# A change to a kernel

A Trainium2 kernel in Tile for eight cores. Each change is traced through the code before it is run; then its result is given, and at the end why.

## The inputs

From the reference program:

~~~python
kernel_name = 'mk_prb_d2_jaxref_r8_a4b85e'
~~~

The reference program's inputs, by name, type and shape, before any split over the cores:

~~~text
L0_attn_x: bfloat16 [32, 256, 128]
L0_attn_Wq: bfloat16 [128, 128]
L0_attn_Wk: bfloat16 [128, 128]
L0_attn_Wv: bfloat16 [128, 128]
L0_attn_Wo: bfloat16 [128, 128]
L0_attn_bo: bfloat16 [128]
L0_ffn_W_qkv: bfloat16 [128, 384]
L0_ffn_b_qkv: bfloat16 [384]
L0_ffn_W_gate: bfloat16 [128, 8]
L0_ffn_b_gate: bfloat16 [8]
L0_ffn_W_experts: bfloat16 [8, 128, 128]
L0_ffn_b_experts: bfloat16 [8, 128]
L1_attn_w_qkv: bfloat16 [384, 128]
L1_attn_w_out: bfloat16 [128, 128]
L1_ffn_w_gate: bfloat16 [352, 128]
L1_ffn_w_up: bfloat16 [352, 128]
L1_ffn_w_down: bfloat16 [128, 352]
~~~

## The kernel

This version passes the check below.

~~~python
import numpy as np
from concourse import mybir
import concourse.bass as bass
from concourse.masks import make_identity
F32 = mybir.dt.float32
F16 = mybir.dt.float16
BF = mybir.dt.bfloat16
I32 = mybir.dt.int32
A = mybir.AluOpType
AF = mybir.ActivationFunctionType
AX = mybir.AxisListType
HA, HK, HB, HG, HD = 8.30552932, 1.00422505, -0.36296846, 0.32713824, -1.89198251
FS = 2.0 ** 15
LN_FS = float(np.log(FS))
FMAX = float(FS * (1 - np.arccos(0.999) / np.pi) ** 16)
FMIN = float(FS * (1 - np.arccos(-0.999) / np.pi) ** 16)
GUARD = 1e-5
SLIM = 9.0
W8 = ("core_a", "core_b", "hbm")
def input_shard_spec():
    return {"L0_attn_x": (W8, None, None)}
def kernel(tc, ins, outs):
    nc = tc.nc
    V, S, P, T, SY = nc.vector, nc.scalar, nc.gpsimd, nc.tensor, nc.sync
    out = outs[0]
    from contextlib import ExitStack
    with ExitStack() as st:
        cst = st.enter_context(tc.tile_pool(name="cst", bufs=1))
        wk = st.enter_context(tc.tile_pool(name="wk", bufs=2))
        sc = st.enter_context(tc.tile_pool(name="sc", bufs=2, space=bass.MemoryType.PSUM))
        pop = st.enter_context(tc.tile_pool(name="pop", bufs=2, space=bass.MemoryType.PSUM))
        ms = st.enter_context(tc.tile_pool(name="ms", bufs=2, space=bass.MemoryType.PSUM))
        def ctile(shape, dt, name):
            return cst.tile(shape, dt, name=name)
        def SCT():
            return sc.tile([128, 1024], F32, name="sct")
        def MST(dt=F32):
            return ms.tile([128, 512 if dt == F32 else 1024], dt, name="mst")
        x = ctile([128, 4, 2, 128], BF, "x")
        xin = ins["L0_attn_x"]
        wqkv = ctile([128, 384], BF, "wqkv")
        wsq = ctile([128, 4, 128], BF, "wsq")
        bq = ctile([128, 2], BF, "bq")
        brow = ctile([1, 128 + 8 + 128], BF, "brow")
        wgate = ctile([128, 8], BF, "wgate")
        wexp = ctile([128, 8, 128], BF, "wexp")
        bexp = ctile([8, 128], BF, "bexp")
        w1 = ctile([128, 3, 128], BF, "w1")
        w1o = ctile([128, 128], BF, "w1o")
        wf = ctile([128, 1120], BF, "wf")
        V.memset(wf[:], 0.0)
        SY.dma_start(out=x[:, 0], in_=xin[0].rearrange("(p t) d -> p t d", t=2))
        S.dma_start(out=wqkv[:], in_=ins["L0_ffn_W_qkv"][:, :])
        S.dma_start(out=bq[:], in_=ins["L0_ffn_b_qkv"][0:256].rearrange("(a p) -> p a", p=128))
        SY.dma_start(out=x[:, 1], in_=xin[1].rearrange("(p t) d -> p t d", t=2))
        SY.dma_start(out=brow[:, 0:128], in_=ins["L0_ffn_b_qkv"][256:384].rearrange("(o n) -> o n", o=1))
        for i, n in enumerate(("L0_attn_Wq", "L0_attn_Wk", "L0_attn_Wv", "L0_attn_Wo")):
            (S, SY)[i % 2].dma_start(out=wsq[:, i], in_=ins[n][:, :])
        for b in (2, 3):
            SY.dma_start(out=x[:, b], in_=xin[b].rearrange("(p t) d -> p t d", t=2))
        SY.dma_start(out=wgate[:], in_=ins["L0_ffn_W_gate"][:, :])
        SY.dma_start(out=brow[:, 128:136], in_=ins["L0_ffn_b_gate"][:].rearrange("(o n) -> o n", o=1))
        SY.dma_start(out=brow[:, 136:264], in_=ins["L0_attn_bo"][:].rearrange("(o n) -> o n", o=1))
        SY.dma_start(out=wexp[:], in_=ins["L0_ffn_W_experts"][:, :, :].rearrange("e d f -> d e f"))
        SY.dma_start(out=bexp[:], in_=ins["L0_ffn_b_experts"][:, :])
        SY.dma_start(out=w1[:], in_=ins["L1_attn_w_qkv"][:, :].rearrange("(a p) d -> p a d", p=128))
        SY.dma_start(out=w1o[:], in_=ins["L1_attn_w_out"][:, :])
        for i, n in enumerate(("L1_ffn_w_gate", "L1_ffn_w_up")):
            SY.dma_start(out=wf[:, 384 * i:384 * i + 256].rearrange("p (a d) -> p a d", a=2),
                         in_=ins[n][0:256, :].rearrange("(a p) d -> p a d", p=128))
            SY.dma_start(out=wf[0:96, 384 * i + 256:384 * i + 384], in_=ins[n][256:352, :])
        SY.dma_start(out=wf[:, 768:1120], in_=ins["L1_ffn_w_down"][:, :])
        ET = mybir.EngineType
        LE = "natural_log_exp_and_others"
        order = st.enter_context(ExitStack())
        order.enter_context(tc.manual_schedule(engines={ET.Activation, ET.DVE}))
        S.preload_act_table_set(LE)
        idf = ctile([128, 128], F32, "idf")
        make_identity(nc, idf[:])
        id16 = ctile([128, 128], F16, "id16")
        V.tensor_copy(id16[:], idf[:])
        idb = ctile([128, 128], BF, "idb")
        V.tensor_copy(idb[:], idf[:])
        eps5 = ctile([128, 1], F32, "eps5")
        V.memset(eps5[:], 1e-5)
        tiny = ctile([128, 1], F32, "tiny")
        V.memset(tiny[:], 1e-12)
        idL = ctile([128, 128], F16, "idL")
        V.tensor_scalar(idL[:], idf[:], HA / HB, None, A.mult)
        idU = ctile([128, 128], F16, "idU")
        V.tensor_scalar(idU[:], idf[:], HD / HB, None, A.mult)
        one16 = ctile([16, 128], BF, "one16")
        V.memset(one16[:], 1.0)
        nhalf = ctile([128, 2], F32, "nhalf")
        P.memset(nhalf[:], -0.5)
        mk = ctile([128, 4], F32, "mk")
        V.tensor_reduce(mk[:], idf[:].rearrange("p (g j d) -> p j g d", g=4, j=4), AX.XY, A.add)
        ones = ctile([1, 128], F16, "ones")
        V.memset(ones[:], 1.0)
        wT = ctile([128, 4, 128], BF, "wT")
        pt = MST(BF)
        for i in range(4):
            T.transpose(pt[:, 128 * i:128 * i + 128], wsq[:, i], idb[:])
        V.tensor_copy(wT[:], pt[:, 0:512])
        wvv = ctile([128, 256], BF, "wvv")
        V.tensor_copy(wvv[:, 0:128], wT[:, 2])
        V.tensor_copy(wvv[:, 128:256], wqkv[:, 256:384])
        def ln_stats(src, tagp):
            n = len(src)
            bs = wk.tile([128, n, 6], F32, name="bs" + tagp)
            mv = wk.tile([128, n, 2], F32, name="mv" + tagp)
            for i in range(n):
                V.bn_stats(bs[:, i], src[i])
            for i in range(n):
                V.bn_aggr(mv[:, i], bs[:, i])
            return mv
        sqb = ctile([128, 1], F32, "sqb")
        V.memset(sqb[:], 0.5 + GUARD)
        hkb = ctile([128, 1], F32, "hkb")
        V.memset(hkb[:], HK)
        hgb = ctile([128, 1], F32, "hgb")
        V.memset(hgb[:], HG + LN_FS)
        xnT = ctile([128, 8, 128], F16, "xnT")
        xnL = ctile([128, 8, 128], F16, "xnL")
        qk = ctile([128, 4, 1024], F16, "qk")
        qhi = ctile([128, 4, 4, 256], F16, "qhi")
        qlo = ctile([128, 4, 4, 256], F16, "qlo")
        ks = ctile([128, 4, 256], F16, "ks")
        qs = ctile([128, 4, 4, 256], F16, "qs")
        vv = ctile([128, 8, 2, 16, 9], F16, "vv")
        P.memset(vv[:, :, :, :, 8:9], 1.0)
        bqs = ctile([128, 2], F32, "bqs")
        V.tensor_copy(bqs[:], bq[:])
        V.tensor_scalar(bqs[:, 0:1], bqs[:, 0:1], float(8 ** -0.5), None, A.mult)
        hs = ctile([128, 16], BF, "hs")
        hsf = ctile([128, 16], F32, "hsf")
        V.tensor_reduce(hsf[:], idf[:].rearrange("p (h d) -> p h d", d=8), AX.X, A.add)
        V.tensor_copy(hs[:], hsf[:])
        qkm = ctile([16, 4, 2], F32, "qkm")
        def pA(b):
            xs = [x[:, b, 0], x[:, b, 1]]
            mv = ln_stats(xs, "a")
            rs = wk.tile([128, 2], F32, name="rsa")
            S.activation(rs[:], mv[:, :, 1], AF.Ln, bias=eps5[:], scale=1.0)
            S.activation(rs[:], rs[:], AF.Exp, scale=-0.5)
            xh = wk.tile([128, 2, 2, 128], F16, name="xh", tag="C")
            for i in range(2):
                V.tensor_scalar(xh[:, 0, i], xs[i], mv[:, i, 0:1], rs[:, i:i + 1], A.subtract, A.mult)
            xf = wk.tile([128, 2, 128], F32, name="xf", tag="D")
            for i in range(2):
                V.tensor_scalar(xf[:, i], xs[i], mv[:, i, 0:1], rs[:, i:i + 1], A.subtract, A.mult)
            V.tensor_tensor(xh[:, 1], xf[:], xh[:, 0], A.subtract)
            for hl, dst in ((0, xnT), (1, xnL)):
                pt = MST(F16)
                for i in range(2):
                    T.transpose(pt[:, 128 * i:][:, 0:128], xh[:, hl, i], id16[:])
                V.tensor_copy(dst[:, 2 * b:2 * b + 2].rearrange("p i t -> p (i t)"), pt[:, 0:256])
        def pB(b):
            pq = MST()
            rhs = xnT[:, 2 * b:2 * b + 2].rearrange("p t d -> p (t d)")
            T.matmul(pq[:, 0:256], wqkv[:, 0:128], rhs, start=True, stop=True)
            T.matmul(pq[:, 256:512], wqkv[:, 128:256], rhs, start=True, stop=True)
            qe = wk.tile([128, 256], F16, name="qe")
            V.tensor_scalar(qe[:], pq[:, 0:256], float(8 ** -0.5), bqs[:, 0:1], A.mult, A.add)
            for j in range(4):
                V.tensor_scalar(qs[:, j, b], qe[:], mk[:, j:j + 1], None, A.mult)
            V.tensor_scalar(ks[:, b], pq[:, 256:512], bqs[:, 1:2], None, A.add)
            pv_ = MST()
            for t in range(2):
                T.matmul(pv_[:, 256 * t:256 * t + 256], xnT[:, 2 * b + t], wvv[:], start=True, stop=False)
                T.matmul(pv_[:, 256 * t + 128:256 * t + 256], ones[:], brow[:, 0:128], start=False, stop=True)
            V.tensor_copy(vv[:, 2 * b:2 * b + 2, :, :, 0:8].rearrange("p t a h d -> p (t a) h d"), pv_[:].rearrange("p (ta h d) -> p ta h d", h=16, d=8))
            sq2 = wk.tile([128, 2, 256], BF, name="sq2", tag="E")
            P.tensor_tensor(sq2[:, 0], qe[:], qe[:], A.mult)
            P.tensor_tensor(sq2[:, 1], ks[:, b], ks[:, b], A.mult)
            pn = MST()
            T.matmul(pn[0:16, :], hs[:], sq2[:].rearrange("p a t -> p (a t)"), start=True, stop=True)
            V.tensor_reduce(qkm[:, b], pn[0:16, :].rearrange("p (a t) -> p a t", a=2), AX.X, A.max)
        pqs, h16s = {}, {}
        def pCa(b):
            pq = MST()
            for t in range(2):
                T.matmul(pq[:, 256 * t:256 * t + 256], xnT[:, 2 * b + t], wT[:, 0:2].rearrange("p a d -> p (a d)"), start=True, stop=False)
                T.matmul(pq[:, 256 * t:256 * t + 256], xnL[:, 2 * b + t], wT[:, 0:2].rearrange("p a d -> p (a d)"), start=False, stop=True)
            sq = wk.tile([128, 512], F32, name="sq", tag="A")
            S.activation(sq[:], pq[:], AF.Square)
            n2 = wk.tile([128, 64], F32, name="n2")
            V.tensor_reduce(n2[:], sq[:].rearrange("p (h d) -> p h d", d=8), AX.X, A.add)
            V.tensor_scalar(n2[:], n2[:], 1e-12, None, A.max)
            pqs[b] = (pq, n2)
        def pCb(b):
            pq, n2 = pqs[b]
            S.activation(n2[:], n2[:], AF.Ln)
            S.activation(n2[:], n2[:], AF.Exp, scale=-0.5)
            qh = wk.tile([128, 64, 8], F32, name="qh", tag="B")
            V.tensor_tensor(qh[:], pq[:].rearrange("p (h d) -> p h d", d=8), n2[:].unsqueeze(2).broadcast_to([128, 64, 8]), A.mult)
            h16 = wk.tile([128, 2, 512], F16, name="h16", tag="C")
            qf = qh[:].rearrange("p h d -> p (h d)")
            V.tensor_copy(h16[:, 0], qf)
            V.tensor_tensor(h16[:, 1], qf, h16[:, 0], A.subtract)
            pt = MST(F16)
            for hl in range(2):
                for a in range(2):
                    for t in range(2):
                        T.transpose(pt[:, 128 * (4 * hl + 2 * a + t):][:, 0:128], h16[:, hl, 256 * t + 128 * a:256 * t + 128 * a + 128], id16[:])
            h16s[b] = pt
        def pCc(b):
            S.copy(qk[:, b], h16s[b][:])
            for j in range(4):
                V.tensor_scalar(qhi[:, j, b], qk[:, b, 0:256], mk[:, j:j + 1], None, A.mult)
                V.tensor_scalar(qlo[:, j, b], qk[:, b, 512:768], mk[:, j:j + 1], None, A.mult)
        pA(0)
        pB(0)
        pA(1)
        u = ctile([128, 2, 8, 1024], F32, "u")
        heads = [(g0 + e, j) for j in range(4) for g0 in (0, 2) for e in range(2)]
        def cscore(pst, ui, b, full):
            for kt in range(2):
                kk = slice(256 + 128 * kt, 256 + 128 * kt + 128)
                kl = slice(768 + 128 * kt, 768 + 128 * kt + 128)
                for term in range(3 if full else 1):
                    for e in range(2):
                        g, j = heads[2 * ui + e]
                        r = slice(32 * g, 32 * g + 32)
                        T.matmul(pst[:, 512 * e + 256 * kt:][:, 0:256], qk[r, b, kl if term == 1 else kk],
                                 (qlo if term == 2 else qhi)[r, j, b],
                                 start=full and term == 0, stop=(term == 2) if full else kt == 1, tile_position=(32 * g, 0))
        def sqrt_pass(b):
            for ui in range(8):
                pst = SCT()
                cscore(pst, ui, b, True)
                S.activation(u[:, b % 2, ui], pst[:], AF.Sqrt, bias=sqb[:], scale=-0.5)
        res = ctile([128, 4, 2, 128], BF, "res")
        epsd = float(1e-6 * FS)
        sc128 = float(128 ** -0.5)
        x1s = ctile([128, 2, 2, 128], F32, "x1s")
        xTs = ctile([128, 2, 512], F16, "xTs")
        tvs = ctile([128, 2, 512], F16, "tvs")
        pTs = ctile([128, 2, 512], F16, "pTs")
        os16 = ctile([128, 8, 128], F16, "os16")
        def pv(po, b, a, ui, Pt):
            for e in range(2):
                g, j = heads[2 * ui + e]
                h = 4 * g + j
                for t in range(2):
                    for kt in range(2):
                        T.matmul(po[:, t, h], Pt[:, 512 * e + 256 * kt + 128 * t:][:, 0:128], vv[:, 2 * b + kt, a, h],
                                 start=(kt == 0), stop=(kt == 1))
        def soft(b, hooks={}):
            po = pop.tile([128, 2, 16, 9], F32, name="po")
            for ui in range(8):
                pst = SCT()
                for kt in range(2):
                    for e in range(2):
                        g, j = heads[2 * ui + e]
                        r = slice(32 * g, 32 * g + 32)
                        T.matmul(pst[:, 512 * e + 256 * kt:][:, 0:256], ks[r, b, 128 * kt:128 * kt + 128], qs[r, j, b],
                                 start=True, stop=True, tile_position=(32 * g, 0))
                p4 = wk.tile([128, 1024], F16, name="p4", tag="B")
                S.activation(p4[:], pst[:], AF.Exp)
                pv(po, b, 1, ui, p4)
                for f in hooks.get(ui, ()):
                    f()
            rd = wk.tile([128, 2, 16], F32, name="rds")
            V.reciprocal(rd[:], po[:, :, :, 8])
            for t in range(2):
                V.tensor_tensor(os16[:, 2 * b + t].rearrange("p (h d) -> p h d", d=8), po[:, t, :, 0:8], rd[:, t].unsqueeze(2).broadcast_to([128, 16, 8]), A.mult)
        def cexp(po, b, ui, ul):
            u16, L = ul
            pst = SCT()
            for e in range(2):
                es = slice(512 * e, 512 * e + 512)
                T.matmul(pst[:, es], idU[:], u16[:, es], start=True, stop=False)
                T.matmul(pst[:, es], idL[:], L[:, es], start=False, stop=False)
            cscore(pst, ui, b, False)
            p4 = wk.tile([128, 1024], F16, name="p4", tag="B")
            S.activation(p4[:], pst[:], AF.Exp, bias=hgb[:], scale=HB)
            V.tensor_scalar(p4[:], p4[:], FMIN, FMAX, A.max, A.min)
            pv(po, b, 0, ui, p4)
        def cos(b, hooks={}):
            po = pop.tile([128, 2, 16, 9], F32, name="po")
            prev = []
            for ui in range(8):
                uu = u[:, b % 2, ui]
                u16 = wk.tile([128, 1024], F16, name="u16")
                P.tensor_copy(u16[:], uu)
                L = wk.tile([128, 1024], F16, name="L", tag="A")
                S.activation(L[:], uu, AF.Ln, bias=hkb[:], scale=-1.0)
                if prev:
                    cexp(po, b, ui - 1, prev)
                prev = (u16, L)
                for f in hooks.get(ui, ()):
                    f()
            cexp(po, b, 7, prev)
            return po
        def fix(b):
            for t in range(2):
                V.copy_predicated(os16[:, 2 * b + t], flag[:].broadcast_to([128, 128]), oslow[:, 2 * b + t])
        def l1a(b, po):
            x1 = x1s[:, b % 2]
            for t in range(2):
                i = 2 * b + t
                rd = wk.tile([128, 16], F32, name="rd")
                V.tensor_scalar(rd[:], po[:, t, :, 8], epsd, None, A.add)
                V.reciprocal(rd[:], rd[:])
                oc = wk.tile([128, 16, 8], F16, name="oc")
                V.tensor_tensor(oc[:], po[:, t, :, 0:8], rd[:].unsqueeze(2).broadcast_to([128, 16, 8]), A.mult)
                pt = MST(F16)
                T.transpose(pt[:, 0:128], oc[:].rearrange("p h d -> p (h d)"), id16[:])
                oT = wk.tile([128, 128], F16, name="oT")
                V.tensor_copy(oT[:], pt[:, 0:128])
                px = MST()
                T.matmul(px[:, 0:128], oT[:], wT[:, 3], start=True, stop=False)
                T.matmul(px[:, 0:128], ones[:], brow[:, 136:264], start=False, stop=False)
                T.matmul(px[:, 0:128], cT[:, i], bexp[:], start=False, stop=False)
                T.matmul(px[:, 0:128], idb[:], x[:, b, t], start=False, stop=False)
                T.matmul(px[:, 0:128], id16[:], os16[:, i], start=False, stop=False)
                for e in range(8):
                    T.matmul(px[:, 0:128], id16[:], ysc[:, i, e], start=False, stop=(e == 7))
                V.tensor_copy(x1[:, t], px[:, 0:128])
            mv = ln_stats([x1[:, 0], x1[:, 1]], "b")
            rs = wk.tile([128, 2], F32, name="rsb")
            P.tensor_scalar(rs[:], mv[:, :, 1], 1e-5, None, A.add)
            P.tensor_tensor(rs[:], rs[:], nhalf[:, 0:2], A.pow)
            x2 = wk.tile([128, 2, 128], F32, name="x2", tag="D")
            x216 = wk.tile([128, 2, 128], F16, name="x216")
            for t in range(2):
                V.tensor_scalar(x2[:, t], x1[:, t], mv[:, t, 0:1], rs[:, t:t + 1], A.subtract, A.mult)
            V.tensor_copy(x216[:], x2[:])
            xq = wk.tile([128, 2, 128], F16, name="xq")
            quant(x2[:].rearrange("p t (n s) -> p (t n) s", s=16), xq[:].rearrange("p t (n s) -> p (t n) s", s=16), 16, "x", V)
            pt = MST(F16)
            for t in range(2):
                T.transpose(pt[:, 128 * t:128 * t + 128], x216[:, t], id16[:])
                T.transpose(pt[:, 256 + 128 * t:256 + 128 * t + 128], xq[:, t], id16[:])
            xT = xTs[:, b % 2]
            V.tensor_copy(xT, pt[:, 0:512])
            pa = MST()
            T.matmul(pa[:, 0:256], Gm[:], xT[:, 0:256], start=True, stop=True)
            for t in range(2):
                T.matmul(pa[:, 256 + 128 * t:256 + 128 * t + 128], xT[:, 128 * t:128 * t + 128], Wvo[:], start=True, stop=True)
            tv = tvs[:, b % 2]
            V.tensor_copy(tv, pa[:])
            pS = MST()
            for t in range(2):
                T.matmul(pS[:, 256 * t:256 * t + 256], tv[:, 128 * t:128 * t + 128], xT[:, 0:256], start=True, stop=False)
                T.matmul(pS[:, 256 * t:256 * t + 256], idb[:], cm[:, t], start=False, stop=True)
            nm = wk.tile([128, 2], F32, name="nm")
            V.tensor_reduce(nm[:], pS[:].rearrange("p (t k) -> p t k", t=2), AX.X, A.max)
            V.tensor_scalar(nm[:], nm[:], -sc128, None, A.mult)
            pSs[b] = (pS, nm)
        pSs = {}
        def l1b(b):
            pS, nm = pSs[b]
            rsum = wk.tile([128, 2], F32, name="rsum")
            pr = wk.tile([128, 2, 256], F16, name="pr", tag="C")
            for t in range(2):
                S.activation(pr[:, t], pS[:, 256 * t:256 * t + 256], AF.Exp, bias=nm[:, t:t + 1], scale=sc128, accum_out=rsum[:, t:t + 1])
            V.reciprocal(rsum[:], rsum[:])
            dg = wk.tile([128, 2, 128], F16, name="dg")
            for t in range(2):
                V.tensor_scalar(dg[:, t], id16[:], rsum[:, t:t + 1], None, A.mult)
            pp = MST()
            for t in range(2):
                for kt in range(2):
                    T.matmul(pp[:, 256 * t + 128 * kt:][:, 0:128], pr[:, t, 128 * kt:128 * kt + 128], dg[:, t], start=True, stop=True)
            V.tensor_copy(pTs[:, b % 2], pp[:])
        gus = {}
        hhs = ctile([128, 2, 2, 352], F32, "hhs")
        def f1(b):
            xT = xTs[:, b % 2]
            for t in range(2):
                pst = SCT()
                T.matmul(pst[:, 0:352], xT[:, 256 + 128 * t:256 + 128 * t + 128], wgu[:, 0], start=True, stop=True)
                T.matmul(pst[:, 512:864], xT[:, 256 + 128 * t:256 + 128 * t + 128], wgu[:, 1], start=True, stop=True)
                hh = hhs[:, b % 2, t]
                S.activation(hh, pst[:, 0:352], AF.Tanh, scale=0.5)
                V.scalar_tensor_tensor(hh, hh, 1.0, pst[:, 0:352], A.add, A.mult)
                V.tensor_tensor(hh, hh, pst[:, 512:864], A.mult)
        def f2(b):
            tv, pT, x1 = tvs[:, b % 2], pTs[:, b % 2], x1s[:, b % 2]
            for t in range(2):
                hh = hhs[:, b % 2, t]
                hq = wk.tile([128, 352], F16, name="hq")
                quant(hh.rearrange("p (n s) -> p n s", s=16), hq[:].rearrange("p (n s) -> p n s", s=16), 22, "h", V if b == 3 and t == 0 else P)
                pt = MST(F16)
                for a in range(3):
                    n = 128 if a < 2 else 96
                    T.transpose(pt[0:n, 128 * a:128 * a + 128], hq[:, 128 * a:128 * a + n], id16[:])
                hT = wk.tile([128, 3, 128], F16, name="hT")
                V.tensor_copy(hT[:, 0:2], pt[:, 0:256].rearrange("p (a t) -> p a t", a=2))
                V.tensor_copy(hT[0:96, 2], pt[0:96, 256:384])
                pf = MST()
                for kt in range(2):
                    T.matmul(pf[:, 0:128], pT[:, 256 * t + 128 * kt:][:, 0:128], tv[:, 256 + 128 * kt:256 + 128 * kt + 128], start=(kt == 0), stop=False)
                for a in range(3):
                    n = 128 if a < 2 else 96
                    T.matmul(pf[:, 0:128], hT[0:n, a], wdn[0:n, a], start=False, stop=(a == 2))
                V.tensor_tensor(res[:, b, t], pf[:, 0:128], x1[:, t], A.add)
        order.close()
        order.enter_context(tc.manual_schedule(engines={ET.Activation}))
        soft(0, {0: [lambda: pCa(0)], 1: [lambda: pB(1)], 2: [lambda: pCb(0)], 3: [lambda: pA(2)], 5: [lambda: pCc(0)]})
        soft(1, {0: [lambda: pCa(1)], 1: [lambda: pB(2)], 2: [lambda: pCb(1)], 3: [lambda: pA(3)], 5: [lambda: pCc(1)]})
        soft(2, {0: [lambda: pCa(2)], 1: [lambda: pB(3)], 2: [lambda: pCb(2)], 5: [lambda: pCc(2)]})
        soft(3, {0: [lambda: pCa(3)], 2: [lambda: pCb(3)], 5: [lambda: pCc(3)]})
        pg = MST()
        lg = ctile([128, 8, 8], F32, "lg")
        for i in range(8):
            T.matmul(pg[:, 8 * i:8 * i + 8], xnT[:, i], wgate[:], start=True, stop=False)
            T.matmul(pg[:, 8 * i:8 * i + 8], xnL[:, i], wgate[:], start=False, stop=False)
            T.matmul(pg[:, 8 * i:8 * i + 8], ones[:], brow[:, 128:136], start=False, stop=True)
        V.tensor_copy(lg[:].rearrange("p i e -> p (i e)"), pg[:, 0:64])
        m8 = ctile([128, 8, 8], F32, "m8")
        rp = ctile([128, 8, 8], F32, "rp")
        for i in range(8):
            V.max(m8[:, i], lg[:, i])
        ex = ctile([128, 8, 8], F32, "ex")
        V.tensor_tensor(ex[:], lg[:], m8[:, :, 0:1].broadcast_to([128, 8, 8]), A.subtract)
        S.activation(ex[:], ex[:], AF.Exp)
        gs = ctile([128, 8], F32, "gs")
        V.tensor_reduce(gs[:], ex[:], AX.X, A.add)
        V.reciprocal(gs[:], gs[:])
        ix = ctile([128, 8, 8], mybir.dt.uint32, "ix")
        for i in range(8):
            V.max_index(ix[:, i], m8[:, i], lg[:, i])
        ixf = ctile([128, 8, 8], F32, "ixf")
        V.tensor_copy(ixf[:], ix[:])
        io = ctile([128, 8], F32, "io")
        P.iota(io[:], pattern=[[1, 8]], base=0, channel_multiplier=0, allow_small_or_imprecise_dtypes=True)
        rp2 = ctile([128, 8, 8], F32, "rp2")
        iob = io[:].unsqueeze(1).broadcast_to([128, 8, 8])
        V.tensor_tensor(rp[:], ixf[:, :, 0:1].broadcast_to([128, 8, 8]), iob, A.is_equal)
        V.tensor_tensor(rp2[:], ixf[:, :, 1:2].broadcast_to([128, 8, 8]), iob, A.is_equal)
        V.tensor_tensor(rp[:], rp[:], rp2[:], A.add)
        V.tensor_tensor(ex[:], ex[:], rp[:], A.mult)
        cb = ctile([128, 8, 8], F32, "cb")
        V.tensor_tensor(cb[:], ex[:], gs[:].unsqueeze(2).broadcast_to([128, 8, 8]), A.mult)
        cb16 = ctile([128, 8, 8], F16, "cb16")
        V.tensor_copy(cb16[:], cb[:])
        cT = ctile([8, 8, 128], F16, "cT")
        pt = MST(F16)
        for i in range(8):
            T.transpose(pt[0:8, 128 * i:128 * i + 128], cb16[:, i], id16[:])
        V.tensor_copy(cT[:].rearrange("p i t -> p (i t)"), pt[0:8, :])
        flag = ctile([128, 1], I32, "flag")
        vi = ctile([16, 2], F32, "vi")
        V.tensor_reduce(vi[:], qkm[:].rearrange("p b a -> p a b"), AX.X, A.max)
        V.tensor_tensor(vi[:, 0:1], vi[:, 0:1], vi[:, 1:2], A.mult)
        vb = ctile([16, 1], BF, "vb")
        V.tensor_scalar(vb[:], vi[:, 0:1], SLIM ** 2, None, A.is_gt)
        pn = MST()
        T.matmul(pn[:, 0:1], one16[:], vb[:], start=True, stop=True)
        V.tensor_copy(flag[:], pn[:, 0:1])
        oslow = ctile([128, 8, 128], F16, "oslow")
        P.memset(oslow[:], 0.0)
        fv = nc.values_load(flag[0:1, 0:1], engines={ET.PE, ET.Activation, ET.DVE}, min_val=0, max_val=16)
        sqrt_pass(0)
        def quant(src, dst, n, tg, E, tie=None):
            am = wk.tile([128, n], F32, name="am" + tg)
            V.tensor_reduce(am[:], src, AX.X, A.max, apply_absolute_value=True)
            sl = wk.tile([128, n], F32, name="sl" + tg)
            V.tensor_scalar(sl[:], am[:], 1.0 / 6.0, 1e-12, A.mult, A.max)
            iv = wk.tile([128, n], F32, name="iv" + tg)
            V.reciprocal(iv[:], sl[:])
            if tie is not None:
                V.tensor_scalar(iv[:], iv[:], tie, None, A.mult)
            y = wk.tile([128, n, 16], F32, name="y" + tg)
            E.tensor_tensor(y[:], src, iv[:].unsqueeze(2).broadcast_to([128, n, 16]), A.mult)
            cc = wk.tile([128, n, 16], F32, name="cc" + tg)
            V.tensor_scalar(cc[:].bitcast(I32), y[:].bitcast(I32), 0x7F800000, None, A.bitwise_and)
            V.tensor_scalar(cc[:], cc[:], 1.0, 1.5 * 2.0 ** 22, A.max, A.mult)
            E.tensor_tensor(y[:], y[:], cc[:], A.add)
            E.tensor_tensor(y[:], y[:], cc[:], A.subtract)
            E.tensor_tensor(dst, y[:], sl[:].unsqueeze(2).broadcast_to([128, n, 16]), A.mult)
        cm = ctile([128, 2, 256], BF, "cm")
        P.memset(cm[:], 0.0)
        for t in range(2):
            P.affine_select(out=cm[:, t].rearrange("p (s k) -> p s k", s=2), in_=cm[:, t].rearrange("p (s k) -> p s k", s=2),
                            compare_op=A.is_ge, fill=-1e30, base=t, pattern=[[-1, 2], [-2, 128]], channel_multiplier=2)
        wfq = ctile([128, 1120], F16, "wfq")
        for c0, n in ((0, 24), (384, 24), (768, 22)):
            quant(wf[:, c0:c0 + 16 * n].rearrange("p (n s) -> p n s", s=16), wfq[:, c0:c0 + 16 * n].rearrange("p (n s) -> p n s", s=16), n, "h", P, tie=1.0 - 2.0 ** -20)
        wgu = ctile([128, 2, 352], F16, "wgu")
        for i in range(2):
            pt = MST(F16)
            for a in range(3):
                n = 128 if a < 2 else 96
                T.transpose(pt[:, 128 * a:128 * a + n], wfq[0:n, 384 * i + 128 * a:384 * i + 128 * a + 128], id16[0:n, 0:n])
            V.tensor_scalar(wgu[:, i], pt[:, 0:352], (1.0, 0.5)[i], None, A.mult)
        wdn = ctile([128, 3, 128], F16, "wdn")
        pt = MST(F16)
        for a in range(3):
            n = 128 if a < 2 else 96
            T.transpose(pt[0:n, 128 * a:128 * a + 128], wfq[:, 768 + 128 * a:768 + 128 * a + n], id16[:])
        V.tensor_copy(wdn[:, 0:2], pt[:, 0:256])
        V.tensor_copy(wdn[0:96, 2], pt[0:96, 256:384])
        Gm = ctile([128, 128], F16, "Gm")
        Wvo = ctile([128, 128], F16, "Wvo")
        w1oT = ctile([128, 128], BF, "w1oT")
        pt = MST(BF)
        T.transpose(pt[:, 0:128], w1o[:], idb[:])
        V.tensor_copy(w1oT[:], pt[:, 0:128])
        pt = MST()
        T.matmul(pt[:, 0:128], w1[:, 0], w1[:, 1], start=True, stop=True)
        T.matmul(pt[:, 128:256], w1[:, 2], w1oT[:], start=True, stop=True)
        V.tensor_copy(Gm[:], pt[:, 0:128])
        V.tensor_copy(Wvo[:], pt[:, 128:256])
        sqrt_pass(1)
        ysc = cst.tile([128, 8, 8, 128], F16, name="ysc", tag="big")
        for i in range(8):
            pst = SCT()
            for h in range(2):
                T.matmul(pst[:, 512 * h:512 * h + 512], xnT[:, i], wexp[:, 4 * h:4 * h + 4].rearrange("p e f -> p (e f)"), start=True, stop=True)
            V.tensor_tensor(ysc[:, i], pst[:].rearrange("p (e f) -> p e f", e=8), cb[:, i].unsqueeze(2).broadcast_to([128, 8, 128]), A.mult)
        with tc.If(fv > 0):
            for i in range(8):
                b, t = i // 2, i % 2
                for g in range(4):
                    r = slice(32 * g, 32 * g + 32)
                    pst = SCT()
                    for j in range(4):
                        T.matmul(pst[:, 256 * j:256 * j + 256], qs[r, j, b, 128 * t:128 * t + 128], ks[r, b], start=True, stop=True, tile_position=(32 * g, 0))
                    nm4 = wk.tile([128, 4], F32, name="nm4")
                    V.tensor_reduce(nm4[:], pst[:].rearrange("p (j k) -> p j k", j=4), AX.X, A.max)
                    V.tensor_scalar(nm4[:], nm4[:], -1.0, None, A.mult)
                    pe_ = wk.tile([128, 1024], F16, name="pe_", tag="B")
                    for j in range(4):
                        S.activation(pe_[:, 256 * j:256 * j + 256], pst[:, 256 * j:256 * j + 256], AF.Exp, bias=nm4[:, j:j + 1])
                    pt = MST(F16)
                    for c in range(8):
                        T.transpose(pt[:, 128 * c:128 * c + 128], pe_[:, 128 * c:128 * c + 128], id16[:])
                    pTt = wk.tile([128, 1024], F16, name="pTt", tag="A")
                    V.tensor_copy(pTt[:], pt[:])
                    pf = MST()
                    for j in range(4):
                        for kt in range(2):
                            T.matmul(pf[:, 9 * j:9 * j + 9], pTt[:, 256 * j + 128 * kt:][:, 0:128], vv[:, 2 * b + kt, 1, 4 * g + j], start=kt == 0, stop=kt == 1)
                    o4 = wk.tile([128, 4, 9], F32, name="o4")
                    V.tensor_copy(o4[:].rearrange("p j d -> p (j d)"), pf[:, 0:36])
                    r4 = wk.tile([128, 4], F32, name="r4")
                    V.reciprocal(r4[:], o4[:, :, 8])
                    V.tensor_tensor(oslow[:, i, 32 * g:32 * g + 32].rearrange("p (j d) -> p j d", j=4), o4[:, :, 0:8], r4[:].unsqueeze(2).broadcast_to([128, 4, 8]), A.mult)
        S.preload_act_table_set(LE)
        po = cos(0)
        fix(0)
        l1a(0, po)
        po = cos(1, {7: [lambda: l1b(0)]})
        fix(1)
        l1a(1, po)
        fix(2)
        fix(3)
        sqrt_pass(2)
        sqrt_pass(3)
        S.preload_act_table_set("exp_and_others")
        l1b(1)
        f1(0)
        f1(1)
        f2(0)
        f2(1)
        S.preload_act_table_set(LE)
        po = cos(2)
        l1a(2, po)
        po = cos(3, {7: [lambda: l1b(2)]})
        l1a(3, po)
        S.preload_act_table_set("exp_and_others")
        f1(2)
        f2(2)
        l1b(3)
        f1(3)
        f2(3)
        order.close()
        every = cst.tile([128, 4, 8, 256], BF, name="every", tag="big")
        with tc.collective(replica_groups=[list(range(8))], shared_outs=[every[:, b] for b in range(4)], sems=4) as cc:
            for b in range(4):
                cc.remote_dma_broadcast_einops(every[:, b], res[:, b].rearrange("p t d -> p (t d)"), remote_sem=cc.sems[b], repeat="R p f -> S p R f")
                cc.wait_inc(cc.sems[b], 16, acquire=[every[:, b]])
        for b in range(4):
            SY.dma_start(out=out[:, :, :].rearrange("(r b) (p t) d -> p b r (t d)", b=4, t=2)[:, b], in_=every[:, b])
~~~

## The check

Each version is built for the chip and then run in the instruction-level simulator with its race detector on. The run must end, and the outputs must be finite and agree with the reference within bounds. A version can fail by a data race, a semaphore race, a deadlock, NaN or inf, wrong values, a read of memory that it has not written, or a refusal by the build. The simulator fills memory that was never written with NaN and refuses most reads of bytes that still belong to an earlier tile. Tile gives a tile its slot at its first write; tiles of one tag take their slots in the order in which the code first writes them, while other ready work may be reordered; a deadlock over slots is found when the kernel is built. The race detector takes semaphore waits and drains, with what follows from them, as order. Queue order serves between TensorE's matmuls and transposes, except in the row-tile case below; on another engine it does not order a compute instruction's write after an earlier compute instruction's read, whatever the distance. It also counts as data races, when nothing orders them, two engines on one PSUM bank and 32-partition quadrant, reads included; two matmuls from different row tiles of one tiling mode into one bank and quadrant; and two Pool instructions in which different Q7 cores both read or both write the same 16 partitions, the cores being counted from each operand's start partition. A wait on an engine's compute instruction covers its earlier compute instructions. Most reads of SBUF or PSUM bytes last written under another tensor's name are refused, padding included.

## Change 1, to the kernel above

~~~diff
--- before.py
+++ after.py
@@ -122,9 +122,8 @@
         V.memset(hgb[:], HG + LN_FS)
         xnT = ctile([128, 8, 128], F16, "xnT")
         xnL = ctile([128, 8, 128], F16, "xnL")
-        qk = ctile([128, 4, 1024], F16, "qk")
-        qhi = ctile([128, 4, 4, 256], F16, "qhi")
-        qlo = ctile([128, 4, 4, 256], F16, "qlo")
+        kst = ctile([96, 2, 4, 256], F16, "kst")
+        qst = ctile([96, 4, 2, 4, 256], F16, "qst")
         ks = ctile([128, 4, 256], F16, "ks")
         qs = ctile([128, 4, 4, 256], F16, "qs")
         vv = ctile([128, 8, 2, 16, 9], F16, "vv")
@@ -194,42 +193,44 @@
             S.activation(n2[:], n2[:], AF.Exp, scale=-0.5)
             qh = wk.tile([128, 64, 8], F32, name="qh", tag="B")
             V.tensor_tensor(qh[:], pq[:].rearrange("p (h d) -> p h d", d=8), n2[:].unsqueeze(2).broadcast_to([128, 64, 8]), A.mult)
-            h16 = wk.tile([128, 2, 512], F16, name="h16", tag="C")
-            qf = qh[:].rearrange("p h d -> p (h d)")
-            V.tensor_copy(h16[:, 0], qf)
-            V.tensor_tensor(h16[:, 1], qf, h16[:, 0], A.subtract)
-            pt = MST(F16)
-            for hl in range(2):
-                for a in range(2):
+            h16 = wk.tile([128, 2, 2, 4, 3, 32], F16, name="h16", tag="C")
+            qf = qh[:].rearrange("p (t a g h) d -> p t a g (h d)", t=2, a=2, g=4)
+            for a in range(2):
+                for t in range(2):
+                    V.tensor_copy(h16[:, t, a, :, 0], qf[:, t, a])
+                    P.tensor_copy(h16[:, t, a, :, 2 - a], h16[:, t, a, :, 0])
+                    V.tensor_tensor(h16[:, t, a, :, 1 + a], qf[:, t, a], h16[:, t, a, :, 0], A.subtract)
+            h16s[b] = []
+            for a in range(2):
+                pt = MST(F16)
+                for g in range(4):
                     for t in range(2):
-                        T.transpose(pt[:, 128 * (4 * hl + 2 * a + t):][:, 0:128], h16[:, hl, 256 * t + 128 * a:256 * t + 128 * a + 128], id16[:])
-            h16s[b] = pt
+                        T.transpose(pt[0:96, 256 * g + 128 * t:][:, 0:128], h16[:, t, a, g].rearrange("p c r -> p (c r)"), id16[:])
+                h16s[b].append(pt)
         def pCc(b):
-            S.copy(qk[:, b], h16s[b][:])
+            qt = wk.tile([96, 1024], F16, name="qt", tag="F")
+            S.copy(qt[:], h16s[b][0][0:96, :])
+            V.tensor_copy(kst[:, b % 2].rearrange("p g t -> p (g t)"), h16s[b][1][0:96, :])
             for j in range(4):
-                V.tensor_scalar(qhi[:, j, b], qk[:, b, 0:256], mk[:, j:j + 1], None, A.mult)
-                V.tensor_scalar(qlo[:, j, b], qk[:, b, 512:768], mk[:, j:j + 1], None, A.mult)
+                V.tensor_scalar(qst[:, j, b % 2].rearrange("p g t -> p (g t)"), qt[:], mk[0:96, j:j + 1], None, A.mult)
         pA(0)
         pB(0)
         pA(1)
         u = ctile([128, 2, 8, 1024], F32, "u")
         heads = [(g0 + e, j) for j in range(4) for g0 in (0, 2) for e in range(2)]
-        def cscore(pst, ui, b, full):
+        def cscore(pst, ui, b, first):
             for kt in range(2):
-                kk = slice(256 + 128 * kt, 256 + 128 * kt + 128)
-                kl = slice(768 + 128 * kt, 768 + 128 * kt + 128)
-                for term in range(3 if full else 1):
-                    for e in range(2):
-                        g, j = heads[2 * ui + e]
-                        r = slice(32 * g, 32 * g + 32)
-                        T.matmul(pst[:, 512 * e + 256 * kt:][:, 0:256], qk[r, b, kl if term == 1 else kk],
-                                 (qlo if term == 2 else qhi)[r, j, b],
-                                 start=full and term == 0, stop=(term == 2) if full else kt == 1, tile_position=(32 * g, 0))
-        def sqrt_pass(b):
+                for e in range(2):
+                    g, j = heads[2 * ui + e]
+                    T.matmul(pst[:, 512 * e + 256 * kt:][:, 0:256], kst[:, b % 2, g, 128 * kt:128 * kt + 128], qst[:, j, b % 2, g],
+                             start=first, stop=first or kt == 1)
+        def sqrt_pass(b, hooks={}):
             for ui in range(8):
                 pst = SCT()
                 cscore(pst, ui, b, True)
                 S.activation(u[:, b % 2, ui], pst[:], AF.Sqrt, bias=sqb[:], scale=-0.5)
+                for f in hooks.get(ui, ()):
+                    f()
         res = ctile([128, 4, 2, 128], BF, "res")
         epsd = float(1e-6 * FS)
         sc128 = float(128 ** -0.5)
@@ -401,8 +402,8 @@
         order.enter_context(tc.manual_schedule(engines={ET.Activation}))
         soft(0, {0: [lambda: pCa(0)], 1: [lambda: pB(1)], 2: [lambda: pCb(0)], 3: [lambda: pA(2)], 5: [lambda: pCc(0)]})
         soft(1, {0: [lambda: pCa(1)], 1: [lambda: pB(2)], 2: [lambda: pCb(1)], 3: [lambda: pA(3)], 5: [lambda: pCc(1)]})
-        soft(2, {0: [lambda: pCa(2)], 1: [lambda: pB(3)], 2: [lambda: pCb(2)], 5: [lambda: pCc(2)]})
-        soft(3, {0: [lambda: pCa(3)], 2: [lambda: pCb(3)], 5: [lambda: pCc(3)]})
+        soft(2, {1: [lambda: pB(3)]})
+        soft(3)
         pg = MST()
         lg = ctile([128, 8, 8], F32, "lg")
         for i in range(8):
@@ -507,7 +508,7 @@
         V.tensor_copy(Wvo[:], pt[:, 128:256])
         sqrt_pass(1)
         ysc = cst.tile([128, 8, 8, 128], F16, name="ysc", tag="big")
-        for i in range(8):
+        def moe(i):
             pst = SCT()
             for h in range(2):
                 T.matmul(pst[:, 512 * h:512 * h + 512], xnT[:, i], wexp[:, 4 * h:4 * h + 4].rearrange("p e f -> p (e f)"), start=True, stop=True)
@@ -541,15 +542,15 @@
                     V.reciprocal(r4[:], o4[:, :, 8])
                     V.tensor_tensor(oslow[:, i, 32 * g:32 * g + 32].rearrange("p (j d) -> p j d", j=4), o4[:, :, 0:8], r4[:].unsqueeze(2).broadcast_to([128, 4, 8]), A.mult)
         S.preload_act_table_set(LE)
-        po = cos(0)
-        fix(0)
+        po = cos(0, {2 * i + 1: [lambda i=i: moe(i)] for i in range(4)})
+        for i in range(4):
+            fix(i)
         l1a(0, po)
-        po = cos(1, {7: [lambda: l1b(0)]})
-        fix(1)
+        po = cos(1, {0: [lambda: pCa(2), lambda: moe(4)], 2: [lambda: pCb(2), lambda: moe(5)], 3: [lambda: pCa(3)], 4: [lambda: moe(6)],
+                     5: [lambda: pCc(2)], 6: [lambda: moe(7)], 7: [lambda: l1b(0)]})
+        pCb(3)
         l1a(1, po)
-        fix(2)
-        fix(3)
-        sqrt_pass(2)
+        sqrt_pass(2, {5: [lambda: pCc(3)]})
         sqrt_pass(3)
         S.preload_act_table_set("exp_and_others")
         l1b(1)
~~~

### Trace

1. The diff, hunk by hunk.
   - Constants: `qk`, `qhi`, `qlo` go; `kst` [96,2,4,256] and `qst` [96,4,2,4,256] F16 come, two batch slots each.
   - `pCb`: `h16` becomes [128,2,2,4,3,32] under tag C; a Pool copy appears; two `MST(F16)` tiles (one per `a`) replace one.
   - `pCc`: new tile `qt`, tag F; `kst` and `qst` written at `b % 2`.
   - `cscore`: one K=96 matmul at partition 0 replaces three K=32 terms (one term where `full` was False, in `cexp`).
   - `sqrt_pass`: gains hooks.
   - `soft(2)`, `soft(3)`: lose the `pCa/pCb/pCc` hooks for b=2,3.
   - The `ysc` loop becomes `moe(i)`, hooked into `cos(0)` and `cos(1)`.
   - `cos(1)`: gets `pCa(2)`, `pCb(2)`, `pCa(3)`, `pCc(2)`, with `l1b(0)` still at 7; `pCb(3)` follows it, and `pCc(3)` sits in `sqrt_pass(2)`.
   - All four `fix` calls come right after `cos(0)`.

2. Do the stacked terms match? For q (a=0): slot 0 hi, slot `2 - a`=2 hi, slot `1 + a`=1 lo. For k (a=1): slot 0 hi, slot 1 hi, slot 2 lo. The 96-row dot product is hi·hi + qlo·khi + qhi·klo, the old three terms. `mk[p,j]` is 1 when (p//8)%4 = j; row 32c+r gives r//8 = j for every c, so `mk[0:96, j:j+1]` masks the right head. In `sqrt_pass`, which had all three terms, values agree; in `cexp` the old call had the hi·hi term alone, and the lo terms are now added.

3. Shapes and operands. Each transpose takes [128,96] into `pt[0:96, 256*g+128*t:]`; g=0,t=0 ends at column 128, g=3,t=1 at 1024, which is 2048 bytes of F16 and one bank. Three blocks of 32 are contiguous in `h16`, so `(c r)` merges. `P.tensor_copy` reads and writes SBUF only. `kst` and `qst` both start at partition 0, so the missing `tile_position` is legal. All 96 rows are written before being read.

4. Accumulation in `cexp`. The idU/idL matmuls write 512 columns of one bank with start on the first; `cscore(..., False)` then adds 256 columns per kt without start. The bits are set for all 512 columns, so both halves add. In `sqrt_pass` each 256-column group is start+stop; clearing bits for the second leaves the first's data intact, which is what the Trainium skill's PSUM page says about `first_mm`.

5. Slot reuse in `kst/qst`: b=2 overwrites slot 0 in hook 5 of `cos(1)`. Readers of slot 0 are `sqrt_pass(0)` and `cos(0)`, both earlier in the code; Tile adds the write-after-read dependency. b=3 overwrites slot 1 in `sqrt_pass(2)` hook 5, after the last `cexp` of `cos(1)`. The data is right.

6. PSUM slots of tag `mst`: `ms` has `bufs=2`. Which tiles live across `cos(1)`?
   - `l1a(0, po)` ends with `pS = MST()`, kept in `pSs[0]`. Its last readers are the Exp activations in `l1b(0)`, at hook 7 of `cos(1)`. Call its slot X.
   - Hook 0, `pCa(2)`: `pq` takes the other slot, Y. Readers: Square, then `qh` in `pCb(2)`.
   - Hook 2, `pCb(2)`: after `qh` Y is free, and the a=0 `pt` takes Y. Its reader is `S.copy(qt[:], h16s[b][0][0:96, :])` in `pCc(2)`, hook 5.
   - The a=1 `pt` needs a slot: X is held until hook 7, Y until the hook 5 copy. It waits.
   - Hook 3, `pCa(3)`: another `pq = MST()`, first written after the a=1 `pt` since tiles of one tag take slots in code order. It waits too.

7. Can the wait be broken by reordering? `pCa(3)` issues `S.activation(sq[:], pq[:], AF.Square)` at hook 3. The scope `tc.manual_schedule(engines={ET.Activation})` was entered before `soft(0)` and is closed only at the last `order.close()`, so ScalarE keeps code order. Hence Square(3) precedes both `S.copy(qt)` of b=2 (hook 5) and the Exps of `l1b(0)` (hook 7).
   - Square(3) needs `pq`(3), which needs a slot after a=1 `pt`(2).
   - That `pt` needs Y, freed by `S.copy(qt)`, or X, freed by `l1b(0)`.
   - Both stand behind Square(3) on ScalarE.

   The cycle is closed, whichever slot is picked.

8. Was this present before? Formerly `cos(1)` had only `l1b(0)` and no MST use before hook 7. In `soft(0)` and `soft(1)`, `pCa` through `pCc` run with no `pS` held: after `pCb` both `pt` tiles fit in two slots, later MST users wait for `pCc`, and no ScalarE reader of a later MST tile precedes that copy. `pA(2)`'s `rs` activations read only SBUF. So the cycle is specific to the new hook order.

9. SBUF space, in bytes per partition. Removed: 3 × 8192 = 24576. Added: 4096 + 16384, tag C 2 × 1024, tag F 2 × 2048: net +2048. Full sum with 32-byte padding: `cst` 165888 (with `u` 65536, `qst` 16384, the big tag 16384, `qs` 8192, `hhs` 5632, `vv` 4608 and the rest), `wk` 2 × 23936 = 47872; total 213760. The SBUF page gives about 208 KiB usable, 212992 in bytes, so the sum is 768 above; without padding it is 212998. The limit is stated as approximate, so a refusal for space is a real second possibility, but this margin alone does not settle it.

10. The remaining places. `moe` uses SCT with a DVE reader and no ScalarE reader; all eight `ysc` entries are made before `l1a(1)`, and `l1a(0)` needs only 0 and 1, written in `cos(0)` hooks 1 and 3. Early `fix(2)`, `fix(3)` overwrite, where `flag` is set, `os16` written by `soft`. `tc.If` no longer sees `ysc`, which it does not use.

11. Weighing. The cycle through two `mst` slots and ScalarE's fixed order holds on every schedule and would be found while the kernel is built. The space total is borderline against an approximate limit and ranks behind. The forecast is a deadlock over slots in `cos(1)`, at Square of `pCa(3)`.

Verdict before the run: it deadlocks (chance of passing: 4 in 100).

### Result

The version was refused by the build.

~~~text
ValueError: Not enough space for pool "wk" with 46.75 kb per partition, max_allocated=0 in MemoryType.SB. There was 45.84375 kb per partition left
Pool allocated at kernel.py:37
~~~

## Trying a fix

Step 9 counted this: `wk` asks 46.75 kb (2 × 23936 bytes), 45.84375 kb are left, so 928 bytes lack. Putting `qt` under tag E saves 2048. The cycle of steps 6 and 7, not yet reported, needs `pCa(3)` behind `pCc(2)`; it moves to hook 6.

~~~diff
--- before.py
+++ after.py
@@ -209,5 +209,5 @@
                 h16s[b].append(pt)
         def pCc(b):
-            qt = wk.tile([96, 1024], F16, name="qt", tag="F")
+            qt = wk.tile([96, 1024], F16, name="qt", tag="E")
             S.copy(qt[:], h16s[b][0][0:96, :])
             V.tensor_copy(kst[:, b % 2].rearrange("p g t -> p (g t)"), h16s[b][1][0:96, :])
@@ -547,6 +547,6 @@
             fix(i)
         l1a(0, po)
-        po = cos(1, {0: [lambda: pCa(2), lambda: moe(4)], 2: [lambda: pCb(2), lambda: moe(5)], 3: [lambda: pCa(3)], 4: [lambda: moe(6)],
-                     5: [lambda: pCc(2)], 6: [lambda: moe(7)], 7: [lambda: l1b(0)]})
+        po = cos(1, {0: [lambda: pCa(2), lambda: moe(4)], 2: [lambda: pCb(2), lambda: moe(5)], 4: [lambda: moe(6)],
+                     5: [lambda: pCc(2)], 6: [lambda: pCa(3), lambda: moe(7)], 7: [lambda: l1b(0)]})
         pCb(3)
         l1a(1, po)
~~~

Tag F's 4096 bytes go and tag E grows by 2048, so `wk` asks 44.75 kb and fits. In `cos(1)` the copy into `qt` frees a slot for the second `pt`, whose VectorE copy frees it for `pq` of `pCa(3)`; the Exps of `l1b(0)` then free the other for `pp`. `l1a(1)` waits for `pCc(3)`, but no earlier ScalarE work needs it. The remaining risk is another cycle among shared tags or an unseen fault, which weighs modestly. Chance of passing: 80 in 100.

The patched version passed the check.

The pass confirms that `wk` now fits. It does not show that the move of `pCa(3)` was needed, since neither hunk ran alone, and the patched version was not run on a chip. The patch cures the fault; `qt` and `sq2` now share two slots, and `pCa(3)` starts later. Tags A and B, already 2048 bytes a slot, look like other places for `qt`. "Step 9 counted this" is wrong about the 928 bytes: step 9 found 768.

## Why change 1 failed

The message's rule decides the case: a pool must fit in the space that the earlier ones leave, and `bufs=2` counts every tag of `wk` twice. Before the change 42848 bytes were left for a `wk` of 41728, a spare of 1120. The change's net growth of 2048 used that up; the patch takes back the same 2048.

On a chip. The build refuses this version, so no program exists and nothing reaches a chip.

The trace in hindsight. Step 9 had the cause in hand and let it go. Both of its totals, padded and unpadded, exceed 212992, yet it wrote that "this margin alone does not settle it", treating the word approximate as slack on the kernel's side without any ground. Its excess falls 160 bytes short of the build's; that difference lies outside the `wk` sum, and the message does not say where.

Step 11 therefore ranked the slot cycle of steps 6 and 7 first. That cycle was never put to the test, because the build stopped on space. On the printed lines it is likely real: Square of `pCa(3)` stood ahead of the copy in `pCc(2)` on an ordered ScalarE. The patched version does not have it, since it calls `pCc(2)` at hook 5 and `pCa(3)` at hook 6.

To carry over. When a change adds a tag to a double-buffered pool in a nearly full SBUF, multiply each new or enlarged tag by `bufs` and set the total against the space left. If every way of counting exceeds the limit, forecast a refusal.
